# A change to a kernel

A Trainium2 kernel in raw Bass. Each change is traced through the code before it is run; then its result is given, and at the end why.

## The kernel

This version passes the check below. Parts that the changes do not touch are left out, as marked.

~~~python
import itertools
import math
from contextlib import ExitStack
import numpy as np
import concourse.bass as bass
from concourse import mybir
from concourse.alu_op_type import AluOpType as ALU
F32 = mybir.dt.float32
F32R = mybir.dt.float32r
BF16 = mybir.dt.bfloat16
INT8, INT32 = (mybir.dt.int8, mybir.dt.int32)
ACT = mybir.ActivationFunctionType
AX = mybir.AxisListType
P = 128
B, S, DIM = (16, 512, 256)
TT = S // P
DC = DIM // P
HEADS, DH = (16, 64)
PAIRS = HEADS // 2
PW = 2 * DH
WS = 128
NW = S // WS
HD = HEADS * DH
HC = HD // P
HID = 1024
FC = HID // P
RANK = 16
# ... lines 28 to 38 left out
def due(count):
    return not isinstance(count, int) or count > 0
def flat(t):
    return t[:, :, :].rearrange('p t n -> p (t n)')
def halves(t, k):
    return t[:, 2 * k:2 * k + 2, :].rearrange('p t n -> p (t n)')
class Norm:
    def __init__(self, nc, name, mem):
        self.sems = semaphores(nc, name, 'st_dve', 'var_dve', 'rstd_pool', 'shift_pool', 'y_act', 'gate')
        self.half = mem['half']
# ... lines 49 to 54 left out
    def stats(self, e, unit, rows, tiles=range(TT)):
# ... lines 56 to 58 left out
        if tiles[-1] == TT - 1:
# ... lines 60 to 69 left out
            e.tensor_scalar(self.ve[:, :], self.mv[:, :, 1], LN_EPS, None, ALU.add).then_inc(g['var_dve'], 1)
    def rstd(self, e, unit):
        g = self.sems
        e.wait_ge(g['var_dve'], unit + 1)
        if due(unit):
            e.wait_ge(g['y_act'], unit)
        e.tensor_tensor(self.rs[:, :], self.ve[:, :], self.half[:, 0:TT], ALU.pow).then_inc(g['rstd_pool'], 1)
        e.wait_ge(g['rstd_pool'], unit + 1)
        e.tensor_tensor(self.shift[:, :], self.minus[:, :], self.rs[:, :], ALU.mult).then_inc(g['shift_pool'], 1)
# ... lines 79 to 87 left out
def setup_attention(nc, io, mem):
# ... lines 89 to 96 left out
    with nc.Block() as block:
        @block.sync
        def _(e):
            for c in range(DC):
                e.dma_start(stages[c], io['wqkv0'][:, c, :]).then_inc(arrived[c], 16)
            e.dma_start(mem['ident'][:, :], io['ident']).then_inc(s['late'], 16)
            e.dma_start(mem['wo'][:, :, :], io['wo0'].rearrange('(c p) n -> p c n', p=P)).then_inc(s['late'], 16)
            e.wait_ge(s['late'], 32)
        @block.scalar
        def _(e):
# ... lines 107 to 109 left out
            for c in range(DC):
                e.wait_ge(arrived[c], 16)
                e.activation(mem['whi'][:, c, :], stages[c], ACT.Copy).then_inc(s['hi_act'], 1)
            e.wait_ge(s['load'], 16 * len(loads))
        @block.gpsimd
        def _(e):
            e.memset(mem['mask'][:, :], 0.0).then_inc(s['zero'], 1)
            e.memset(mem['half'][:, :], -0.5).then_inc(s['zero'], 1)
# ... lines 118 to 141 left out
def run_attention(nc, io, mem, psum):
# ... lines 143 to 150 left out
    ident, wo, qT, kT, v, ot = (mem['ident'], mem['wo'], mem['qT'], mem['kT'], mem['v'], mem['ot'])
    sm, ex, pt, nm, rs, rc = (mem['sm'], mem['ex'], mem['pt'], mem['nm'], mem['rs'], mem['rc'])
    ra, rb, qr, sq, ss, rl, rn = (mem[k] for k in ('ra', 'rb', 'qr', 'sq', 'ss', 'rl', 'rn'))
    def span(w):
        lo, hi = (max(0, w - 1), min(NW - 1, w + 1))
        return lo, hi, (hi - lo + 1) * WS
    def rows(h):
# ... lines 158 to 215 left out
    def pe_k_transpose(e, m, par):
        e.wait_ge(g['qt_dve'], m + 1)
# ... lines 218 to 221 left out
    def pe_scores(e, i, m, par, w):
        if w == 0:
            e.wait_ge(g['kt_act'], m + 1)
        for j in range(2):
            lo, hi, width = span(w + j)
# ... lines 227 to 230 left out
            for h in range(2):
                e.matmul(SC[j][h][:, 0:width], qT[par][rows(h), (w + j) * WS:(w + j + 1) * WS],
                    kT[par][rows(h), lo * WS:(hi + 1) * WS], start=True, stop=True).then_inc(g['sc_pe'], 1)
    def pe_transpose_weights(e, i, w, h, follows):
        lo, hi, width = span(w)
# ... lines 236 to 243 left out
    def pe_values(e, n, p):
        e.wait_ge(g['pt_act'], NW * n + NW)
        e.wait_ge(g['pt_dve'], NW * n + NW)
        for w in range(NW):
            lo, hi, width = span(w)
# ... lines 249 to 261 left out
    def pe_half(e, at):
        n, p, u, i, w = (at.pair, at.p, at.u, at.window, at.w)
        seq, pair = (at.b + (p + 2) // PAIRS, (p + 2) % PAIRS)
# ... lines 265 to 321 left out
    def act_x(e, seq, k):
        e.wait_ge(g['xt_pe'], 2 * seq + k + 1)
        e.activation(token_half(xhi, k), QK[:, :].rearrange('p (c n) -> p c n', c=DC),
            ACT.Copy).then_inc(g['xh_act'], 1)
    def act_project(e, m, p, t):
        e.wait_ge(g['pj_pe'], TT * m + t + 1)
        e.activation(v[p % 4][:, t, :], PJ[t % 2][:, 2 * PW:3 * PW], ACT.Copy)
        e.activation(sq[:, t, :], PJ[t % 2][:, 0:2 * PW], ACT.Square).then_inc(g['sq_act'], 1)
    def act_norms(e, m, par):
        e.wait_ge(g['ss_dve'], m + 1)
        e.activation(rl[:, :], ss[:, 1, :], ACT.Ln).then_inc(g['rl_act'], 1)
        e.wait_ge(g['rl_act'], m + 1)
        e.activation(rn[:, par, :], rl[:, :], ACT.Exp, scale=-0.5).then_inc(g['rn_act'], 1)
    def act_k_evacuate(e, m, par):
        e.wait_ge(g['kt_pe'], m + 1)
        e.activation(kT[par][:, :], QK[:, :], ACT.Copy).then_inc(g['kt_act'], 1)
    def act_exp(e, i, w, h):
        lo, hi, width = span(w)
# ... lines 340 to 342 left out
    def act_evacuate_weights(e, i, w):
        lo, hi, width = span(w)
        e.wait_ge(g['t_pe'], 2 * i + 1)
        e.activation(pt[0][w][:, 0:width], TP[:, 0:width], ACT.Copy).then_inc(g['pt_act'], 1)
    def act_o_evacuate(e, n, p):
        e.wait_ge(g['pv_pe'], n + 1)
        e.activation(ot[:, p, :], QK[:, :], ACT.Copy).then_inc(g['ot_act'], 1)
    def act_next_weights(e, k):
        e.wait_ge(w1_in[k % 2], 16 * (k // 2 + 1))
        e.activation(w1_hi[:, w1_columns(k)], w1_raw[k % 2], ACT.Copy).then_inc(g['w1_act'], 1)
# ... lines 353 to 397 left out
    def dve_x(e, seq, k):
        e.wait_ge(g['xh_act'], 2 * seq + k + 1)
        e.tensor_tensor(token_half(xlo, k), QK[:, :].rearrange('p (c n) -> p c n', c=DC),
            token_half(xhi, k).bitcast(F32), ALU.subtract).then_inc(g['xl_dve'], 1)
    def dve_rotate(e, m, t):
# ... lines 403 to 407 left out
        half = 'p (h s d) -> p h s d'
# ... lines 409 to 411 left out
    def dve_norms(e, m):
        e.wait_ge(g['sq_act'], TT * m + TT)
        e.tensor_reduce(ss[:, 0, :], sq[:, :, :].rearrange('p t (h d) -> p (t h) d', d=DH), AX.X,
            ALU.add).then_inc(g['raw_dve'], 1)
        e.wait_ge(g['raw_dve'], m + 1)
        e.tensor_scalar(ss[:, 1, :], ss[:, 0, :], NORM_FLOOR ** 2, None, ALU.max).then_inc(g['ss_dve'], 1)
    def dve_q_evacuate(e, m, par):
        e.wait_ge(g['qt_pe'], m + 1)
        e.tensor_copy(qT[par][:, :], QK[:, :]).then_inc(g['qt_dve'], 1)
    def dve_mask_max(e, i, par, w, h):
        lo, hi, width = span(w)
# ... lines 423 to 434 left out
    def dve_evacuate_weights(e, i, w):
        lo, hi, width = span(w)
        e.wait_ge(g['t_pe'], 2 * i + 2)
        e.tensor_copy(pt[1][w][:, 0:width], TPS[1][:, 0:width]).then_inc(g['pt_dve'], 1)
    def dve_residual(e, seq, k):
# ... lines 440 to 444 left out
        e.tensor_tensor(halves(mem['res'], k), QK[:, :], halves(mem['xres'], k), ALU.add).then_inc(g['op_dve'], 1)
# ... lines 446 to 497 left out
    def pool_rotate(e, m, par, t):
        e.wait_ge(g['rot_dve'], TT * m + t + 1)
        e.tensor_tensor(qr[par][:, t, :], ra[:, t % 2, :], rb[:, t % 2, :], ALU.add).then_inc(g['rot_pool'], 1)
    def pool_k_norm(e, m, par):
# ... lines 502 to 504 left out
        factor = rn[:, par, :].rearrange('p (t h) -> p t h', t=TT)[:, :, 2:4]
        e.tensor_tensor(keys, keys, factor.unsqueeze(3).to_broadcast([P, TT, 2, DH]),
            ALU.mult).then_inc(g['kn_pool'], 1)
    def pool_softmax(e, i, w):
        lo, hi, width = span(w)
        e.wait_ge(g['rc_dve'], i + 1)
        e.sem_inc(g['gate'], 1)
        for h in range(2):
            row = ex[h][w][:, 0:width]
            e.tensor_scalar(row, row, 0.0, rc[:, w, h:h + 1], ALU.add, ALU.mult).then_inc(g['exn_pool'], 1)
    def pool_next_weights(e, k):
        e.wait_ge(g['w1_act'], k + 1)
        e.tensor_tensor(w1_lo[:, w1_columns(k)], w1_raw[k % 2], w1_hi[:, w1_columns(k)].bitcast(F32),
            ALU.subtract).then_inc(g['w1_pool'], 1)
    def pool_half(e, at):
# ... lines 520 to 530 left out
        if at.at(1, 0) and not at.first:
            norm.rstd(e, at.b - 1)
        if w1_piece(at) is not None:
            pool_next_weights(e, w1_piece(at))
    x_tiles = io['x'].rearrange('(b t p) d -> b p t d', t=TT, p=P)
    y_tiles = io['y1'].rearrange('(b t p) d -> b p t d', t=TT, p=P)
    def tile(tiles, i):
        return tiles[i] if isinstance(i, int) else tiles[bass.ds(i, 1)].rearrange('a p t d -> p (a t) d')
    with nc.Block() as block:
        @block.sync
        def _(e):
# ... lines 542 to 560 left out
            raw = io['wqkv1'][:, DC:3 * DC, :].rearrange('p k n -> p (k n)')
# ... lines 562 to 571 left out
        def _(e):
# ... lines 573 to 580 left out
            norm.rstd(e, B - 1)
# ... lines 582 to 635 left out
def attention_memory(nc, stack, shared):
    def sb(name, shape, dt=F32):
        return stack.enter_context(nc.sbuf_tensor('a_' + name, shape, dt))
    mem = {k: sb(k, v) for k, v in dict(q_scale=[P, DH], k_scale=[P, DH], wo=[P, HC, DIM],
        ot=[P, PAIRS, S], mask=[P, 3 * WS], half=[P, TT * 4], cos=[P, TT,
            2 * PW], sin=[P, TT,
        2 * PW], xin=[P, TT, DIM], xres=[P, TT, DIM], res=[P, TT, DIM], ra=[P, 2, 2 * PW], rb=[P, 2, 2 * PW],
        sq=[P, TT, 2 * PW], ss=[P, 2, TT * 4], rl=[P, TT * 4], rn=[P, 2, TT * 4], nm=[P, NW, 2], rs=[P, NW, 2],
        rc=[P, NW, 2], **Norm.buffers('ln1')).items()}
    mem['whi'], mem['wlo'] = (sb(k, [P, DC, 3 * HD], F32R) for k in ('whi', 'wlo'))
    mem['xhi'], mem['xlo'] = (sb(k, [P, DC, S], F32R) for k in ('xhi', 'xlo'))
    for k in ('qT', 'kT'):
        mem[k] = [sb(f'{k}{i}', [P, S]) for i in range(2)]
    mem['qr'] = [sb(f'qr{i}', [P, TT, 2 * PW]) for i in range(2)]
    mem['v'] = [sb(f'v{i}', [P, TT, PW]) for i in range(4)]
    mem['weights'] = sb('pt', [P, 2 * NW * 3 * WS])
    pt = mem['weights'][:, :].rearrange('p (h w n) -> p h w n', h=2, w=NW)
    mem['pt'] = [[pt[:, h, w, :] for w in range(NW)] for h in range(2)]
    for k, n in dict(sm=2, ex=4).items():
        mem[k] = [[sb(f'{k}{h}{i}', [P, 3 * WS]) for i in range(n)] for h in range(2)]
    mem.update(shared)
    mem['trig'] = flat(mem['res']).rearrange('p (t k d) -> p t k d', t=TT, k=4)
    return mem
def attention_psum(nc, stack):
    def ps(name):
        return stack.enter_context(nc.psum_tensor(name, [P, 512], F32))
    return {'sc': [[ps(f'sc{j}{h}') for h in range(2)] for j in range(2)], 'tp': ps('tp'),
        'pj': [ps('pj0'), ps('pj1')],
        'qk': ps('qk')}
def run_layers(nc, io, mem, psum):
    K_BANK, V_BANK, Q_BANK = psum['a']
# ... lines 667 to 679 stand in the diff
    FIRST, LAST = (-3, B + 2)
    def inside(s):
        return 0 <= s < B
    def kv_unit(b, c):
        return (b + 1, c - 1) if c else (b, HC - 1)
    def at_unit(b, c):
        return (b, c - 1) if c else (b - 1, HC - 1)
    def out_unit(b, c):
        return (b, c - 2) if c >= 2 else (b - 1, HC - 2 + c)
    def square_unit(b, c):
        return (b - 2, c - 1) if c else (b - 3, FC - 1)
    down_unit = square_unit
    def y2_rows(s):
        return mem['y2'][s % 4]
    def y3_rows(s):
        return mem['y3'][s % 3]
    def row_pair(name):
        return mem[name][:, :].unsqueeze(1).to_broadcast([P, 2, DIM])
# ... lines 698 to 701 left out
    fc_rows, fc_less, fc_tern = (mem[k] for k in ('fc_rows', 'fc_less', 'fc_tern'))
    proj_rows, proj_less, proj_tern = (mem[k] for k in ('proj_rows', 'proj_less', 'proj_tern'))
    st, fc_t = (mem['wst'], mem['fc_t'])
# ... lines 705 to 709 left out
    def dve_begin(e):
# ... lines 711 to 714 left out
        link(e, e.tensor_scalar(xs[:, 0:1], mem['top'][:, 1:2], 1.0 / INT_MAX, SCALE_FLOOR, ALU.mult, ALU.max))
        link(e, e.reciprocal(xs[:, 1:2], xs[:, 0:1]))
    def dve_int8_weights(e):
        e.wait_ge(i['int8'], 16)
        e.tensor_copy(flat(mem['w8']), flat(mem['w8raw']).bitcast(INT8)).then_inc(w['ready_dve'], 1)
    def dve_biases(e):
        e.wait_ge(i['bias'], 16 * 4)
        for name in ('q', 'k'):
            e.tensor_scalar(mem['nb' + name][:, :], mem['b' + name][:, :], -1.0, None, ALU.mult)
            last = e.tensor_scalar(mem['one_b' + name][:, :], mem['b' + name][:, :], 1.0, None, ALU.add)
        last.then_inc(w['ready_dve'], 1)
        e.wait_ge(w['ready_dve'], 2)
    def dve_scales(e, count, n):
        link(e, e.tensor_scalar(st[:, 1, 0:count], st[:, 0, 0:count], 1.0 / n, SCALE_FLOOR, ALU.mult, ALU.max))
        e.tensor_scalar(st[:, 2, 0:count], st[:, 1, 0:count], 0.5, None, ALU.mult)
        link(e, e.tensor_scalar(st[:, 3, 0:count], st[:, 1, 0:count], -0.5, None, ALU.mult))
    def dve_fc_scales(e):
        e.wait_ge(i['fc'], 32)
        for h in range(2):
            last = e.tensor_reduce(st[:, 0, 4 * h:4 * h + 4], fc_rows[h], AX.X, ALU.add,
                apply_absolute_value=True)
        link(e, last)
        dve_scales(e, FC, DIM)
    def dve_fc_less(e):
        for c in range(FC):
            last = e.tensor_scalar(fc_less[c // 4][:, c % 4, :], fc_rows[c // 4][:, c % 4, :], st[:, 3, c:c + 1],
                None, ALU.is_lt)
        link(e, last)
    def dve_fc_tern(e, h):
        for c in range(4):
            last = e.scalar_tensor_tensor(fc_tern[h][:, c, :], fc_rows[h][:, c, :],
                st[:, 2, 4 * h + c:4 * h + c + 1],
                fc_less[h][:, c, :], ALU.is_gt, ALU.subtract)
        link(e, last)
    def dve_fc_difference(e):
        for h in range(2):
            last = e.tensor_tensor(fc_less[h], fc_tern[h], fc_rows[h], ALU.subtract)
        link(e, last)
    def dve_fc_sum(e):
        for h in range(2):
            last = e.tensor_tensor(fc_less[h], fc_less[h], fc_rows[h], ALU.add)
        last.then_inc(w['sum_dve'], 1)
        e.wait_ge(w['sum_dve'], 1)
    def dve_fc_scaled(e):
        for c in range(FC):
            last = e.tensor_scalar(fc_tern[c // 4][:, c % 4, :], fc_less[c // 4][:, c % 4, :], st[:, 1, c:c + 1],
                None, ALU.mult)
        last.then_inc(w['tern_dve'], 1)
    def dve_rank(e):
        for k in range(2):
            e.wait_ge(w['bu_pe'], k + 1)
            e.tensor_copy(mem['bu'][:, k * 512:(k + 1) * 512], O[k][0:RANK, :]).then_inc(w['bu_dve'], 1)
    def dve_fc_rank(e, c):
        e.wait_ge(i['rank'], 16 * 4)
        e.wait_ge(w['tr_act'], 4)
        for k in range(2):
            e.wait_ge(w['lr_pe'], 2 * c + k + 1)
            part = fc_t[c][:, k * 512:(k + 1) * 512]
            e.scalar_tensor_tensor(part, D[k][:, :], mem['gate'][:, 0:1], part, ALU.mult,
                ALU.add).then_inc(w['lr_dve'], 1)
    def dve_fc_low(e, c):
        for k in range(2):
            cols = slice(k * 512, (k + 1) * 512)
            e.wait_ge(w['fhi_act'], 2 * c + k + 1)
            last = e.tensor_tensor(mem['flo'][:, c, cols], fc_t[c][:, cols], mem['fhi'][:, c, cols].bitcast(F32),
                ALU.subtract)
        if c == DC - 1:
            last.then_inc(w['ready_dve'], 1)
    def dve_proj_scales(e):
        e.wait_ge(i['proj'], 32)
        for c in range(DC):
            last = e.tensor_reduce(st[:, 0, c:c + 1], proj_rows[c], AX.X, ALU.add, apply_absolute_value=True)
        link(e, last)
        dve_scales(e, DC, HID)
    def dve_proj_less(e):
        e.wait_ge(w['tr_pe'], 4)
        for c in range(DC):
            last = e.tensor_scalar(proj_less[c], proj_rows[c], st[:, 3, c:c + 1], None, ALU.is_lt)
        link(e, last)
    def dve_proj_tern(e):
        for c in range(DC):
            last = e.scalar_tensor_tensor(proj_tern[c], proj_rows[c], st[:, 2, c:c + 1], proj_less[c], ALU.is_gt,
                ALU.subtract)
        last.then_inc(w['tern_dve'], 1)
        e.wait_ge(w['set_pool'], 1)
        for c in range(DC):
            last = e.tensor_scalar(mem['diag'][:, c * P:(c + 1) * P], ident[:, :], st[:, 1, c:c + 1], None,
                ALU.mult)
        last.then_inc(w['diag_dve'], 1)
    def dve_weights(e, b, c):
        if (b, c) == (-2, 0):
            dve_int8_weights(e)
            dve_biases(e)
        if (b, c) == (-2, 5):
            dve_fc_scales(e)
        if (b, c) == (-1, 0):
            dve_fc_less(e)
        if (b, c) in ((-1, 1), (-1, 2)):
# ... lines 813 to 823 stand in the diff
            dve_fc_low(e, c - 1)
        if (b, c) == (0, 3):
            dve_proj_scales(e)
        if (b, c) == (0, 4):
            dve_proj_less(e)
        if (b, c) == (0, 5):
            dve_proj_tern(e)
# ... lines 831 to 833 left out
    def pe_fc_transpose(e, n):
        t, h = divmod(n, 2)
        e.wait_ge(w['tern_dve'], 1)
        if due(n - 1):
            e.wait_ge(w['tr_act'], n - 1)
        for c in range(4):
            last = e.transpose(D[n % 2][:, c * P:(c + 1) * P], fc_tern[h][:, c, t * P:(t + 1) * P], ident[:, :])
        last.then_inc(w['tr_pe'], 1)
    def pe_rank(e):
        e.wait_ge(i['rank'], 16 * 4)
        for k in range(2):
            e.matmul(O[k][0:RANK, :], mem['fb'], mem['u_t'][:, k * 512:(k + 1) * 512], start=True,
                stop=True).then_inc(w['bu_pe'], 1)
    def pe_fc_rank(e, c):
        e.wait_ge(w['bu_dve'], 2)
        e.wait_ge(w['tr_act'], 4)
        if c:
            e.wait_ge(w['lr_dve'], 2)
        for k in range(2):
            e.matmul(D[k][:, :], mem['v'][:, c * P:(c + 1) * P], mem['bu'][:, k * 512:(k + 1) * 512], start=True,
                stop=True).then_inc(w['lr_pe'], 1)
    def pe_proj_transpose(e, n):
        e.wait_ge(w['tern_dve'], 2)
        if n < 2:
            e.wait_ge(w['lr_dve'], 4)
        else:
            e.wait_ge(w['tr_act'], 4 + n - 1)
        for k, (t, c) in enumerate(itertools.product(range(2), range(2))):
            last = e.transpose(D[n % 2][:, k * P:(k + 1) * P], proj_tern[c][:, (2 * n + t) * P:(2 * n + t + 1) * P],
                ident[:, :])
        last.then_inc(w['tr_pe'], 1)
    def pe_proj_scales(e):
        e.wait_ge(w['tr_act'], 7)
        e.wait_ge(w['diag_dve'], 1)
        e.matmul(D[0][:, 0:DIM], mem['ones'], mem['diag'], start=True, stop=True).then_inc(w['psc_pe'], 1)
# ... lines 869 to 881 left out
    def act_fc_rows(e, n):
        t, h = divmod(n, 2)
        e.wait_ge(w['tr_pe'], n + 1)
        e.activation(fc_t[t][:, h * 512:(h + 1) * 512], D[n % 2][:, :], ACT.Copy).then_inc(w['tr_act'], 1)
    def act_fc_high(e, c):
        for k in range(2):
            e.wait_ge(w['lr_dve'], 2 * c + k + 1)
            cols = slice(k * 512, (k + 1) * 512)
            e.activation(mem['fhi'][:, c, cols], fc_t[c][:, cols], ACT.Copy).then_inc(w['fhi_act'], 1)
    def act_proj_rows(e, n):
        e.wait_ge(w['tr_pe'], 4 + n + 1)
        e.activation(halves(mem['proj_t'], n), D[n % 2][:, :], ACT.Copy).then_inc(w['tr_act'], 1)
    def query_columns(b, c):
        return ((c - 1) // 2, slice((c - 1) % 2 * 512,
            ((c - 1) % 2 + 1) * 512)) if b == -1 and 1 <= c <= 4 else None
    def act_query_weights(e, c, cols):
        e.wait_ge(i['wq'], 32)
# ... lines 899 to 904 stand in the diff
            for n in (2 * (c - 6), 2 * (c - 6) + 1):
                act_fc_rows(e, n)
        if (b, c) in ((0, 0), (0, 1)):
            act_fc_high(e, c)
        if (b, c) in ((0, 6), (0, 7)):
            for n in (2 * (c - 6), 2 * (c - 6) + 1):
                act_proj_rows(e, n)
        if (b, c) == (0, 7):
            e.wait_ge(w['psc_pe'], 1)
            e.activation(mem['psc'][:, :], D[0][:, 0:DIM], ACT.Copy).then_inc(w['tr_act'], 1)
    def pool_query_weights(e, c, cols, n):
# ... lines 916 to 921 stand in the diff
        e.memset(mem['unround'][:, :], -ROUND)
        e.memset(mem['half'][:, :], -0.5)
        e.memset(mem['ones'], 1.0).then_inc(w['set_pool'], 1)
        e.wait_ge(w['set_pool'], 1)
    def pe_rows_transpose(e, dst, src, c, identity):
        for t in range(TT):
            last = e.transpose(dst[:, t * P:(t + 1) * P], src[:, t, c * P:(c + 1) * P], identity)
        return last
    def pe_split_product(e, bank, hi, lo, xhi, xlo, col):
        parts = [(a, x, c) for c in range(DC) for a, x in ((hi, xhi), (hi, xlo), (lo, xhi))]
        for k, (a, x, c) in enumerate(parts):
# ... lines 933 to 935 left out
    def pe_chunk(e, which, bank, s, c):
        if which == 'q':
            hi, lo = (mem['wq_hi'], mem['wq_lo'])
        else:
            hi, lo = (mem[k][:, 'kv'.index(which), :, :] for k in ('w1_hi', 'w1_lo'))
        return pe_split_product(e, bank, hi, lo, mem['y2hi'][s % 2],
            mem['y2lo'][s % 2], c)
    def pe_round_transpose(e, s):
        e.wait_ge(g['xr_act'], s + 1)
        if due(s):
            e.wait_ge(g['y2l_dve'], 2 * s)
        for c in range(DC):
            last = pe_rows_transpose(e, T16[:, c * S:(c + 1) * S], mem['xi'], c, mem['ident16'][:, :])
        last.then_inc(g['xi_pe'], 1)
    def pe_int8(e, s, k):
# ... lines 951 to 956 left out
        for t in (2 * k, 2 * k + 1):
            for c in range(DC):
                last = e.matmul(T[:, t % 2 * DIM:(t % 2 + 1) * DIM], mem['xi_t'][:, c, t * P:(t + 1) * P],
                    mem['w8'][:, c, :], start=c == 0, stop=c == DC - 1)
        last.then_inc(g['f0_pe'], 1)
    def pe_y2(e, s, c):
        if c == 0:
            e.wait_ge(n2.sems['y_act'], s + 1)
            if due(s - 2):
# ... lines 966 to 969 left out
    def pe_y3(e, s, c):
        if c:
            e.wait_ge(g['y3l_dve'], 2 * s + 1)
        else:
            e.wait_ge(n3.sems['y_act'], s + 1)
# ... lines 975 to 981 left out
    def pe_k(e, s, c):
        if c == 0:
            e.wait_ge(g['y2l_dve'], 2 * s + 2)
        if due(HC * s + c):
            e.wait_ge(g['ku_dve'], HC * s + c)
        pe_chunk(e, 'k', K_BANK, s, c).then_inc(g['k_pe'], 1)
    def pe_v(e, s, c):
        if inside(s - 3):
            e.wait_ge(g['sq_dve'], FC * (s - 3) + c + 1)
        elif due(HC * s + c):
            e.wait_ge(g['v_dve'], HC * s + c)
        pe_chunk(e, 'v', V_BANK, s, c).then_inc(g['v_pe'], 1)
    def pe_q(e, s, c):
        if (s, c) == (0, 0):
            e.wait_ge(w['wq_pool'], 4)
        if due(HC * s + c):
            e.wait_ge(g['qu_dve'], HC * s + c)
        pe_chunk(e, 'q', Q_BANK, s, c).then_inc(g['q_pe'], 1)
    def pe_rows_product(e, banks, parts, c):
        for t in range(TT):
            bank = banks[t // 2]
            for k, (xt, weight) in enumerate(parts):
                last = e.matmul(bank[:, t % 2 * DIM:(t % 2 + 1) * DIM], xt[:, t * P:(t + 1) * P], weight[:, c, :],
                    start=c == 0 and t % 2 == 0 and k == 0, stop=c == HC - 1 and k == len(parts) - 1,
# ... lines 1006 to 1018 stand in the diff
        if (s, c) == (0, 0):
            e.wait_ge(w['ready_dve'], 3)
        if inside(kv_unit(s + 2, c)[0]):
            e.wait_ge(g['v_dve'], HC * (s + 3) + c)
        elif due(FC * s + c):
            e.wait_ge(g['sq_dve'], FC * s + c)
        pe_split_product(e, V_BANK, mem['fhi'], mem['flo'], mem['y3hi'], mem['y3lo'], c).then_inc(g['h_pe'], 1)
    def pe_down(e, s, c):
# ... lines 1027 to 1029 left out
        if c == 0 and due(s):
            e.wait_ge(g['p_dve'], 2 * s)
        parts = [(mem['rhi'][c % 2], mem['proj_t']), (mem['rlo'][c % 2], mem['proj_t'])]
        pe_rows_product(e, D, parts, c).then_inc(g['d_pe'], 1)
# ... lines 1034 to 1059 left out
    def act_high(e, pe, out, dst, s, c):
        e.wait_ge(g[pe], 2 * s + c + 1)
        e.activation(dst[:, c, :], T[:, :], ACT.Copy).then_inc(g[out], 1)
    def act_round(e, s):
        e.wait_ge(g['qf_dve'], 2 * s + 2)
        if due(s):
            e.wait_ge(g['xi_pe'], s)
        e.activation(flat(mem['xi']), flat(mem['qf']), ACT.Identity,
            bias=mem['unround'][:, 0:1]).then_inc(g['xr_act'], 1)
    def act_round_transposed(e, s):
        e.wait_ge(g['xi_pe'], s + 1)
        if due(s):
            e.wait_ge(g['f0_pe'], 2 * s)
        e.activation(flat(mem['xi_t']), T16, ACT.Copy).then_inc(g['xi_act'], 1)
    def act_negative_exp(e, bank, buf, c, bias, part, out, event):
        e.activation(buf, bank[:, :], ACT.Relu, bias=mem[bias][:, c:c + 1], scale=-1.0).then_inc(g[part], 1)
        e.wait_ge(g[part], event + 1)
        e.activation(buf, buf, ACT.Exp, scale=-1.0).then_inc(g[out], 1)
    def act_k(e, s, c):
        if (s, c) == (0, 0):
            e.wait_ge(w['ready_dve'], 2)
        e.wait_ge(g['k_pe'], HC * s + c + 1)
# ... lines 1082 to 1104 stand in the diff
        if due(n - 1):
            e.wait_ge(g['d_pe'], n - 1)
        e.activation(mem['rhi'][c % 2], mem['sq'][c % 2], ACT.Copy).then_inc(g['rh_act'], 1)
    def act_gelu(e, s, k):
        e.wait_ge(g['o_dve'], 2 * s + k + 1)
        e.activation(mem['g1'][:, k, :], mem['gx'][:, k, :], ACT.Square).then_inc(g['gs_act'], 1)
    def act_gelu_gate(e, s, k):
        e.wait_ge(g['gc_dve'], 2 * (2 * s + k) + 2)
        t = mem['g2'][:, k, :]
        e.activation(t, t, ACT.Exp, scale=-2.0 * GELU_C).then_inc(g['gl_act'], 1)
        e.wait_ge(g['gl_act'], 2 * (2 * s + k) + 1)
        e.activation(t, t, ACT.Ln, bias=1.0).then_inc(g['gl_act'], 1)
        e.wait_ge(g['gl_act'], 2 * (2 * s + k) + 2)
        e.activation(t, t, ACT.Exp, scale=-1.0).then_inc(g['gz_act'], 1)
    def act_step(e, b, c):
        kv, at, square = (kv_unit(b, c), at_unit(b, c), square_unit(b, c))
        if inside(square[0]):
            act_square_high(e, *square)
# ... lines 1123 to 1126 left out
        if c == 7 and inside(b - 1):
            n3.apply(e, b - 1, y3_rows(b - 1))
# ... lines 1129 to 1154 left out
    def dve_round(e, s):
        e.wait_ge(g['y_in'], 16 * (s + 1))
        if due(s):
            e.wait_ge(g['xr_act'], s)
        q, y = (flat(mem['qf']), flat(mem['y1']))
        e.tensor_scalar(q, y, xs[:, 1:2], INT_MIN, ALU.mult, ALU.max).then_inc(g['qf_dve'], 1)
        e.wait_ge(g['qf_dve'], 2 * s + 1)
        e.tensor_scalar(q, q, INT_MAX, ROUND, ALU.min, ALU.add).then_inc(g['qf_dve'], 1)
    def dve_int8_scale(e, s, k):
        e.wait_ge(g['f0_pe'], 2 * s + k + 1)
        if (s, k) == (0, 0):
            e.wait_ge(i['rows'], 32)
        if k == 0 and due(s - 3):
            e.wait_ge(g['y3_pool'], 2 * (s - 3))
        e.scalar_tensor_tensor(tile_pair(y2_rows(s), k), bank_rows(T), xs[:, 0:1], row_pair('ws'), ALU.mult,
            ALU.mult).then_inc(g['f0_dve'], 1)
    def dve_low(e, act, out, dst, hi, s, c):
        e.wait_ge(g[act], 2 * s + c + 1)
# ... lines 1173 to 1185 stand in the diff
        ks, kb, inv, cc = (mem['su'][:, s % 2, :], *(mem[k][:, :] for k in ('kb', 'ki', 'cc')))
        e.reciprocal(inv, ks)
        e.tensor_tensor(kb, ks, mem['bv'][:, :], ALU.mult).then_inc(g['kv_dve'], 1)
        e.wait_ge(g['kv_dve'], 4 * s + 1)
        e.tensor_tensor(kb, kb, mem['kv'][:, :], ALU.add).then_inc(g['kv_dve'], 1)
        e.wait_ge(g['kv_dve'], 4 * s + 2)
        e.tensor_tensor(cc, kb, inv, ALU.mult).then_inc(g['kv_dve'], 1)
        e.wait_ge(g['kv_dve'], 4 * s + 3)
        e.tensor_scalar(mem['nc'][:, :], cc, -1.0, None, ALU.mult).then_inc(g['kv_dve'], 1)
    def dve_at(e, s, c):
        n = HC * s + c
        e.wait_ge(g['qz_act'], n + 1)
        if c == 0:
# ... lines 1199 to 1226 stand in the diff
        e.wait_ge(g['gb_pool'], 2 * s + k + 1)
        t = mem['g2'][:, k, :]
        e.tensor_tensor(t, mem['g1'][:, k, :], mem['gx'][:, k, :], ALU.mult).then_inc(g['gc_dve'], 1)
        e.wait_ge(g['gc_dve'], 2 * (2 * s + k) + 1)
        e.tensor_scalar(t, t, -25.0, None, ALU.max).then_inc(g['gc_dve'], 1)
    def dve_gelu(e, s, k):
        e.wait_ge(g['gz_act'], 2 * s + k + 1)
        e.tensor_tensor(mem['g1'][:, k, :], mem['g2'][:, k, :], mem['gx'][:, k, :], ALU.mult).then_inc(g['gm_dve'],
            1)
    def dve_down(e, s, k):
        e.wait_ge(g['d_pe'], FC * s + FC)
        if k == 0 and due(s):
            e.wait_ge(g['y4_pool'], 2 * s)
        e.tensor_tensor(bank_rows(mem['dn'][:, k, :]), bank_rows(D[k]), row_pair('psc'),
            ALU.mult).then_inc(g['p_dve'], 1)
    def dve_stats(e, norm, added, s, rows):
        e.wait_ge(g[added], 2 * s + 2)
        norm.stats(e, s, rows)
    def dve_step(e, b, c):
        kv, at = (kv_unit(b, c), at_unit(b, c))
# ... lines 1247 to 1256 left out
        if c == 4 and inside(b - 3):
            dve_stats(e, n4, 'y4_pool', b - 3, y3_rows(b - 3))
        if c == 5 and inside(b - 1):
            dve_gelu(e, b - 1, 1)
        if c == 6 and inside(b - 1):
            dve_stats(e, n3, 'y3_pool', b - 1, y3_rows(b - 1))
# ... lines 1263 to 1289 left out
    def pool_bias(e, s):
        e.wait_ge(g['y_in'], 16 * (s + 1))
        if s == 0:
            e.wait_ge(i['rows'], 32)
        e.wait_ge(g['qf_dve'], 2 * s + 1)
        e.tensor_tensor(mem['y1'][:, :, :], mem['y1'][:, :, :],
            mem['bias'][:, :].unsqueeze(1).to_broadcast([P, TT, DIM]), ALU.add).then_inc(g['yb_pool'], 1)
    def pool_int8_sum(e, s, k):
        e.wait_ge(g['f0_dve'], 2 * s + k + 1)
        e.wait_ge(g['yb_pool'], s + 1)
        rows = halves(y2_rows(s), k)
        e.tensor_tensor(rows, rows, halves(mem['y1'], k), ALU.add).then_inc(g['s2_pool'], 1)
    def pool_gelu_inner(e, s, k):
        e.wait_ge(g['gs_act'], 2 * s + k + 1)
        e.tensor_scalar(mem['g1'][:, k, :], mem['g1'][:, k, :], GELU_A, 1.0, ALU.mult,
            ALU.add).then_inc(g['gb_pool'], 1)
    def pool_gelu_sum(e, s, k):
        e.wait_ge(g['gm_dve'], 2 * s + k + 1)
        if k == 0 and due(s - 2):
            e.wait_ge(g['y_out'], 16 * (s - 2))
        e.tensor_tensor(halves(y3_rows(s), k), mem['g1'][:, k, :], halves(y2_rows(s), k),
            ALU.add).then_inc(g['y3_pool'], 1)
    def pool_down_sum(e, s, k):
# ... lines 1313 to 1318 stand in the diff
        if due(n - 1):
            e.wait_ge(g['d_pe'], n - 1)
# ... lines 1321 to 1327 stand in the diff
            pool_bias(e, b + 2)
# ... lines 1329 to 1337 stand in the diff
            n4.rstd(e, b - 3)
# ... lines 1339 to 1348 stand in the diff
        for b in range(FIRST, LAST + 1):
            for c in range(HC):
                step(e, b, c)
    y1 = io['y1'].rearrange('(b t p) d -> b p t d', t=TT, p=P)
    out = io['out'].rearrange('(b t p) d -> b p t d', t=TT, p=P)
    with nc.Block() as block:
        @block.sync
        def _(e):
            e.dma_start(mem['y1'][:, :, :], y1[1]).then_inc(g['y_in'], 16)
            e.dma_start(mem['w8raw'][:, :, :], io['w8'].rearrange('(c p) n -> p c n', p=P)).then_inc(i['int8'], 16)
            for name in ('ws', 'bias'):
                e.dma_start(mem[name][:, :], broadcast_rows(io[name], DIM)).then_inc(i['rows'], 16)
            fc_tiles = io['w_fc'].rearrange('(h c p) n -> h p c n', h=2, p=P)
            proj_tiles = io['w_proj'].rearrange('(c p) n -> c p n', p=P)
            for c in range(DC):
                e.dma_start(mem['wq_raw'][c], io['wqkv1'][:, c, :]).then_inc(i['wq'], 16)
            for h in range(2):
                e.dma_start(fc_rows[h], fc_tiles[h]).then_inc(i['fc'], 16)
            for b in range(FIRST, LAST + 1):
                if b == -1:
                    e.wait_ge(w['sum_dve'], 1)
                    for c in range(DC):
                        e.dma_start(proj_rows[c], proj_tiles[c]).then_inc(i['proj'], 16)
                if inside(b + 3) and b > FIRST:
                    e.wait_ge(g['s2_pool'], 2 * (b + 3))
                    e.dma_start(mem['y1'][:, :, :], y1[b + 4]).then_inc(g['y_in'], 16)
                if inside(b - 3):
                    e.wait_ge(n4.sems['y_act'], b - 2)
                    if due(b - 3):
# ... lines 1378 to 1383 left out
            pool_begin(e)
            all_steps(e, pool_step)
        @block.scalar
        def _(e):
            for dst, src in ((mem['bq'][:, :], io['bq']), (mem['bk'][:, :], io['bk']), (mem['bv'][:, :], io['bv']),
                (mem['bo'][:, :], broadcast_rows(io['bo'], DIM))):
                e.dma_start(dst, src).then_inc(i['bias'], 16)
# ... lines 1391 to 1397 stand in the diff
        def _(e):
            dve_begin(e)
            all_steps(e, dve_step)
        @block.tensor
        def _(e):
            pe_begin(e)
            all_steps(e, pe_step)
# ... lines 1405 to 1412 stand in the diff
        **Norm.buffers('ln4')).items()}
    mem['wq_hi'], mem['wq_lo'] = (sb(k, [P, DC, HD], F32R) for k in ('wq_hi', 'wq_lo'))
    mem['fhi'], mem['flo'] = (sb(k, [P, DC, HID], F32R) for k in ('fhi', 'flo'))
    mem['proj_t'] = sb('proj_t', [P, FC, DIM], F32R)
    for k, n in dict(y2=4, y3=3).items():
        mem[k] = [sb(f'{k}_{i}', [P, TT, DIM]) for i in range(n)]
# ... lines 1419 to 1446 stand in the diff
    def ps(name):
        return stack.enter_context(nc.psum_tensor(name, [P, 512], F32))
    return {'a': [ps(k) for k in ('k', 'v_up', 'q')], 'o': [ps('out0'), ps('out1')],
        'd': [ps('down0'), ps('down1')], 't': ps('t')}
def build(nc, io):
    with ExitStack() as both:
        shared = {k: both.enter_context(nc.sbuf_tensor('s_' + k, v, F32)) for k,
            v in dict(amax=[P, TT * B], ident=[P,
            P]).items()}
        for k in ('w1_hi', 'w1_lo'):
            shared[k] = both.enter_context(nc.sbuf_tensor('s_' + k, [P, 2, DC, HD], F32R))
        with ExitStack() as stack:
            mem, psum = (attention_memory(nc, stack, shared), attention_psum(nc, stack))
            setup_attention(nc, io, mem)
            run_attention(nc, io, mem, psum)
        with ExitStack() as stack:
            mem, psum = (layers_memory(nc, stack, shared), layers_psum(nc, stack))
            run_layers(nc, io, mem, psum)
# ... lines 1465 to 1467 left out
def rotary_tables():
    inv_freq = (1.0 / 10000.0 ** (np.arange(0, DH, 2, dtype=np.float32) / DH)).astype(np.float32)
    n = np.arange(S)[:, None]
# ... lines 1471 to 1479 left out
def chunk_bias(v):
    return np.ascontiguousarray(v.reshape(HC, P).T)
def kernel(**inputs):
    import concourse.bacc as bacc
    from concourse.bass_utils import run_bass_kernel_spmd
    a = {k: np.asarray(v) for k, v in inputs.items()}
    arrays = {'x': a['L0_attn_x'].reshape(B * S, DIM), 'wqkv0': pair_columns(a['L0_attn_w_qkv']),
# ... lines 1487 to 1489 left out
        'ws': a['L0_ffn_weight_scale'].reshape(DIM), 'bias': a['L0_ffn_bias'],
        'wqkv1': chunk_columns([a['L1_attn_wq'], a['L1_attn_wk'], a['L1_attn_wv']]),
        'bq': chunk_bias(a['L1_attn_bq']), 'bk': chunk_bias(a['L1_attn_bk']), 'bv': chunk_bias(a['L1_attn_bv']),
        'wo1': a['L1_attn_wo'].reshape(HD, DIM), 'bo': a['L1_attn_bo'], 'fast_b': a['L1_ffn_fast_b'],
        'w_fc': a['L1_ffn_w_fc'], 'w_proj': a['L1_ffn_w_proj'], 'u_t': np.ascontiguousarray(a['L1_ffn_u'].T),
        'v': a['L1_ffn_v'], 'gate': a['L1_ffn_gate'].reshape(1, 1)}
    nc = bacc.Bacc('TRN2', target_bir_lowering=False, num_devices=1)
    io = {k: nc.dram_tensor(k, v.shape, mybir.dt.from_np(v.dtype), kind='ExternalInput').ap() for k,
        v in arrays.items()}
    io['y1'] = nc.dram_tensor('y1', ((B + 1) * S, DIM), F32, kind='Internal').ap()
    io['out'] = nc.dram_tensor('out', (B * S, DIM), F32, kind='ExternalOutput').ap()
    build(nc, io)
    result = run_bass_kernel_spmd(nc, [arrays], core_ids=[0])
    return result.results[0]['out'].reshape(B, S, DIM)
~~~

## The check

Each version is built for the chip and then run in the instruction-level simulator with its race detector on. The run must end, and the outputs must be finite and agree with the reference within bounds. A version can fail by a data race, a semaphore race, a deadlock, NaN or inf, wrong values, a read of memory that it has not written, or a refusal by the build. The simulator fills memory that was never written with NaN and refuses most reads of bytes that still belong to an earlier tile.

## Change 1, to the kernel above

~~~diff
--- before.py
+++ after.py
@@ -667,13 +667,13 @@
     O, D, T = (psum['o'], psum['d'], psum['t'])
     g = semaphores(nc, 'lay', 'y_in', 'qf_dve', 'xr_act', 'xi_pe', 'xi_act', 'f0_pe', 'f0_dve', 'yb_pool',
         's2_pool', 'y2_pe', 'y2h_act', 'y2l_dve', 'k_pe', 'v_pe', 'q_pe', 'h_pe', 'kr_act', 'ke_act', 'ku_dve',
-        'v_dve', 'kv_dve', 'qr_act', 'qe_act', 'qt_dve', 'qu_dve', 'ql_act', 'qz_act', 'at_dve', 'o_pe', 'o_dve',
+        'v_dve', 'kv_dve', 'qr_act', 'qe_act', 'qt_dve', 'qu_dve', 'ql_act', 'qz_act', 'at_dve', 'al_pool', 'o_pe', 'o_dve',
         'gs_act', 'gb_pool', 'gc_dve', 'gl_act', 'gz_act', 'gm_dve', 'y3_pool', 'y3_pe', 'y3h_act', 'y3l_dve',
         'r_act', 'sq_dve', 'rh_act', 'rl_pool', 'd_pe', 'p_dve', 'y4_pool', 'y_out')
     i = semaphores(nc, 'in', 'int8', 'rows', 'fc', 'bias', 'rank', 'proj', 'wo', 'wq')
     w = semaphores(nc, 'wts', 'set_pool', 'top_dve', 'top_pe', 'xs_dve', 'chain', 'ready_dve', 'tern_dve', 'tr_pe',
         'tr_act', 'bu_pe',
-        'bu_dve', 'lr_pe', 'lr_dve', 'fhi_act', 'diag_dve', 'psc_pe', 'wq_act', 'wq_pool', 'sum_dve')
+        'bu_dve', 'lr_pe', 'lr_dve', 'fhi_act', 'diag_dve', 'psc_pe', 'wq_act', 'wq_pool', 'wo_act', 'wo_pool', 'sum_dve')
     n2, n3, n4 = (Norm(nc, name, mem) for name in ('ln2', 'ln3', 'ln4'))
     ident, xs = (mem['ident'], mem['xs'])
     T16 = T[:, :].bitcast(BF16)
@@ -813,11 +813,12 @@
             dve_fc_tern(e, c - 1)
         if (b, c) == (-1, 3):
             dve_fc_difference(e)
-            dve_rank(e)
         if (b, c) == (-1, 4):
             dve_fc_sum(e)
         if (b, c) == (-1, 5):
             dve_fc_scaled(e)
+        if (b, c) == (-1, 6):
+            dve_rank(e)
         if (b, c) in ((0, 0), (0, 1)):
             dve_fc_rank(e, c)
         if (b, c) in ((0, 1), (0, 2)):
@@ -899,6 +900,8 @@
         e.activation(mem['wq_hi'][:, c, cols], mem['wq_raw'][c][:, cols], ACT.Copy).then_inc(w['wq_act'],
             1)
     def act_weights(e, b, c):
+        if out_weights_piece(b, c) is not None:
+            act_out_weights(e, out_weights_piece(b, c))
         if query_columns(b, c):
             act_query_weights(e, *query_columns(b, c))
         if (b, c) in ((-1, 6), (-1, 7)):
@@ -916,6 +919,19 @@
         e.wait_ge(w['wq_act'], n)
         e.tensor_tensor(mem['wq_lo'][:, c, cols], mem['wq_raw'][c][:, cols], mem['wq_hi'][:, c, cols].bitcast(F32),
             ALU.subtract).then_inc(w['wq_pool'], 1)
+    def out_weights_piece(b, c):
+        steps = ((-2, 7), (-1, 0), (-1, 5), (-1, 6))
+        return steps.index((b, c)) if (b, c) in steps else None
+    def out_columns(name, n):
+        rows = mem[name] if name == 'wo_raw' else mem[name][:, :, :]
+        return rows.rearrange('p c n -> p (c n)')[:, n * 512:(n + 1) * 512]
+    def act_out_weights(e, n):
+        e.wait_ge(i['wo'], 16)
+        e.activation(out_columns('wo_hi', n), out_columns('wo_raw', n), ACT.Copy).then_inc(w['wo_act'], 1)
+    def pool_out_weights(e, n):
+        e.wait_ge(w['wo_act'], n + 1)
+        e.tensor_tensor(out_columns('wo_lo', n), out_columns('wo_raw', n), out_columns('wo_hi', n).bitcast(F32),
+            ALU.subtract).then_inc(w['wo_pool'], 1)
     def pool_begin(e):
         e.memset(mem['eps'][:, :], LIN_EPS)
         e.memset(mem['ln_eps'][:, :], math.log(LIN_EPS))
@@ -1006,13 +1022,15 @@
                     skip_group_check=True)
         return last
     def pe_out(e, s, c):
-        e.wait_ge(g['at_dve'], HC * s + c + 1)
+        e.wait_ge(g['al_pool'], HC * s + c + 1)
         if (s, c) == (0, 0):
-            e.wait_ge(i['wo'], 16)
+            e.wait_ge(w['wo_pool'], 4)
             e.wait_ge(w['bu_dve'], 2)
         if c == 0 and due(s):
             e.wait_ge(g['o_dve'], 2 * s)
-        pe_rows_product(e, O, [(mem['at'][c % 2], mem['wo'])], c).then_inc(g['o_pe'], 1)
+        hi, lo = (mem['ahi'][c % 2], mem['alo'][c % 2])
+        pe_rows_product(e, O, [(hi, mem['wo_hi']), (lo, mem['wo_hi']), (hi, mem['wo_lo'])], c).then_inc(g['o_pe'],
+            1)
     def pe_up(e, s, c):
         if c == 0:
             e.wait_ge(g['y3l_dve'], 2 * s + 2)
@@ -1082,23 +1100,25 @@
         act_negative_exp(e, K_BANK, mem['ek'], c, 'nbk', 'kr_act', 'ke_act', HC * s + c)
     def act_q(e, s, c):
         e.wait_ge(g['q_pe'], HC * s + c + 1)
+        if (s, c) == (0, 0):
+            e.wait_ge(w['wo_pool'], 4)
         act_negative_exp(e, Q_BANK, mem['eq'], c, 'nbq', 'qr_act', 'qe_act', HC * s + c)
     def act_q_inverse(e, s, c):
         n = HC * s + c
         e.wait_ge(g['qu_dve'], n + 1)
-        if due(n - 1):
-            e.wait_ge(g['at_dve'], n - 1)
-        z = mem['z'][c % 2]
-        e.activation(z, mem['uq'][c % 2], ACT.Ln, bias=mem['eps'][:, 0:1],
+        if due(n):
+            e.wait_ge(g['at_dve'], n)
+        z = mem['z']
+        e.activation(z, mem['uq'], ACT.Ln, bias=mem['eps'][:, 0:1],
             scale=mem['su'][:, s % 2, c:c + 1]).then_inc(g['ql_act'], 1)
         e.wait_ge(g['ql_act'], n + 1)
         e.activation(z, z, ACT.Exp, bias=mem['ln_eps'][:, 0:1], scale=-1.0).then_inc(g['qz_act'], 1)
     def act_relu(e, s, c):
         n = FC * s + c
         e.wait_ge(g['h_pe'], n + 1)
-        if due(n - 1):
-            e.wait_ge(g['sq_dve'], n - 1)
-        e.activation(mem['r'][c % 2], V_BANK[:, :], ACT.Relu).then_inc(g['r_act'], 1)
+        if due(n):
+            e.wait_ge(g['sq_dve'], n)
+        e.activation(mem['r'], V_BANK[:, :], ACT.Relu).then_inc(g['r_act'], 1)
     def act_square_high(e, s, c):
         n = FC * s + c
         e.wait_ge(g['sq_dve'], n + 1)
@@ -1173,13 +1193,15 @@
         e.tensor_tensor(dst[:, c, :], T[:, :], hi[:, c, :].bitcast(F32), ALU.subtract).then_inc(g[out], 1)
     def dve_k(e, s, c):
         e.wait_ge(g['ke_act'], HC * s + c + 1)
-        e.scalar_tensor_tensor(mem['uk'][c % 2], K_BANK[:, :], mem['one_bk'][:, c:c + 1], mem['ek'], ALU.add,
+        if due(HC * s + c):
+            e.wait_ge(g['v_dve'], HC * s + c)
+        e.scalar_tensor_tensor(mem['uk'], K_BANK[:, :], mem['one_bk'][:, c:c + 1], mem['ek'], ALU.add,
             ALU.max,
             accum_out=mem['su'][:, s % 2, c:c + 1]).then_inc(g['ku_dve'], 1)
     def dve_v(e, s, c):
         e.wait_ge(g['ku_dve'], HC * s + c + 1)
         e.wait_ge(g['v_pe'], HC * s + c + 1)
-        e.scalar_tensor_tensor(mem['uk'][c % 2], mem['uk'][c % 2], 1.0, V_BANK[:, :], ALU.mult, ALU.mult,
+        e.scalar_tensor_tensor(mem['uk'], mem['uk'], 1.0, V_BANK[:, :], ALU.mult, ALU.mult,
             accum_out=mem['kv'][:, c:c + 1]).then_inc(g['v_dve'], 1)
     def dve_sums(e, s):
         e.wait_ge(g['v_dve'], HC * s + HC)
@@ -1199,28 +1221,33 @@
             e.wait_ge(g['kv_dve'], 4 * s + 4)
         if due(n - 1):
             e.wait_ge(g['o_pe'], n - 1)
-        e.tensor_scalar(mem['at'][c % 2], mem['z'][c % 2], mem['nc'][:, c:c + 1], mem['cc'][:, c:c + 1], ALU.mult,
-            ALU.add).then_inc(g['at_dve'], 1)
+        factor, term = (mem['nc'][:, c:c + 1], mem['cc'][:, c:c + 1])
+        e.tensor_scalar(mem['ahi'][c % 2], mem['z'], factor, term, ALU.mult, ALU.add)
+        if due(n):
+            e.wait_ge(g['al_pool'], n)
+        e.tensor_scalar(mem['at'], mem['z'], factor, term, ALU.mult, ALU.add).then_inc(g['at_dve'], 1)
     def dve_q(e, s, c):
         n = HC * s + c
         e.wait_ge(g['qe_act'], n + 1)
         e.tensor_scalar(mem['eq'], mem['eq'], -1.0, 1.0, ALU.add, ALU.add).then_inc(g['qt_dve'], 1)
         e.wait_ge(g['qt_dve'], n + 1)
-        if due(n - 1):
-            e.wait_ge(g['ql_act'], n - 1)
-        e.scalar_tensor_tensor(mem['uq'][c % 2], Q_BANK[:, :], mem['one_bq'][:, c:c + 1], mem['eq'], ALU.add,
+        if due(n):
+            e.wait_ge(g['ql_act'], n)
+        e.scalar_tensor_tensor(mem['uq'], Q_BANK[:, :], mem['one_bq'][:, c:c + 1], mem['eq'], ALU.add,
             ALU.max).then_inc(g['qu_dve'], 1)
     def dve_square(e, s, c):
         n = FC * s + c
         e.wait_ge(g['r_act'], n + 1)
         if due(n - 1):
             e.wait_ge(g['rl_pool'], n - 1)
-        e.scalar_tensor_tensor(mem['sq'][c % 2], V_BANK[:, :], 0.0, mem['r'][c % 2], ALU.max,
+        e.scalar_tensor_tensor(mem['sq'][c % 2], V_BANK[:, :], 0.0, mem['r'], ALU.max,
             ALU.mult).then_inc(g['sq_dve'], 1)
     def dve_out_bias(e, s, k):
         e.wait_ge(g['o_pe'], HC * s + HC)
         if k == 0 and due(s):
             e.wait_ge(g['gm_dve'], 2 * s)
+        if k == 0 and due(s - 1):
+            e.wait_ge(g['y4_pool'], 2 * (s - 1))
         e.tensor_tensor(bank_rows(mem['gx'][:, k, :]), bank_rows(O[k]), row_pair('bo'),
             ALU.add).then_inc(g['o_dve'], 1)
     def dve_gelu_inner(e, s, k):
@@ -1313,6 +1340,13 @@
         e.wait_ge(g['p_dve'], 2 * s + k + 1)
         rows = halves(y3_rows(s), k)
         e.tensor_tensor(rows, rows, mem['dn'][:, k, :], ALU.add).then_inc(g['y4_pool'], 1)
+    def pool_at_low(e, s, c):
+        n = HC * s + c
+        e.wait_ge(g['at_dve'], n + 1)
+        if due(n - 1):
+            e.wait_ge(g['o_pe'], n - 1)
+        e.tensor_tensor(mem['alo'][c % 2], mem['at'], mem['ahi'][c % 2].bitcast(F32),
+            ALU.subtract).then_inc(g['al_pool'], 1)
     def pool_square_low(e, s, c):
         n = FC * s + c
         e.wait_ge(g['rh_act'], n + 1)
@@ -1321,7 +1355,7 @@
         e.tensor_tensor(mem['rlo'][c % 2], mem['sq'][c % 2], mem['rhi'][c % 2].bitcast(F32),
             ALU.subtract).then_inc(g['rl_pool'], 1)
     def pool_step(e, b, c):
-        square = square_unit(b, c)
+        square, at = (square_unit(b, c), at_unit(b, c))
         if inside(square[0]):
             pool_square_low(e, *square)
         if c == 0 and inside(b + 2):
@@ -1329,9 +1363,6 @@
         if c == 1 and inside(b - 3):
             for k in range(2):
                 pool_down_sum(e, b - 3, k)
-        if c == 2 and inside(b - 1):
-            for k in range(2):
-                pool_gelu_inner(e, b - 1, k)
         if c in (3, 4) and inside(b + 2):
             pool_int8_sum(e, b + 2, c - 3)
         if c == 4 and inside(b - 3):
@@ -1339,10 +1370,17 @@
         if c == 5 and inside(b - 1):
             for k in range(2):
                 pool_gelu_sum(e, b - 1, k)
+        if c == 6 and inside(b - 1):
+            n3.rstd(e, b - 1)
+        if inside(at[0]):
+            pool_at_low(e, *at)
+        if c == 2 and inside(b - 1):
+            for k in range(2):
+                pool_gelu_inner(e, b - 1, k)
         if c == 5 and inside(b + 2):
             n2.rstd(e, b + 2)
-        if c == 6 and inside(b - 1):
-            n3.rstd(e, b - 1)
+        if out_weights_piece(b, c) is not None:
+            pool_out_weights(e, out_weights_piece(b, c))
         if query_columns(b, c):
             pool_query_weights(e, *query_columns(b, c), c)
     def all_steps(e, step):
@@ -1391,7 +1429,7 @@
             for dst, src in ((mem['u_t'], io['u_t']), (mem['v'], io['v']), (mem['fb'], io['fast_b']),
                 (mem['gate'][:, :], io['gate'].to_broadcast([P, 1]))):
                 e.dma_start(dst, src).then_inc(i['rank'], 16)
-            e.dma_start(mem['wo'][:, :, :], io['wo1'].rearrange('(c p) n -> p c n', p=P)).then_inc(i['wo'], 16)
+            e.dma_start(mem['wo_raw'], io['wo1'].rearrange('(c p) n -> p c n', p=P)).then_inc(i['wo'], 16)
             e.wait_ge(w['set_pool'], 1)
             all_steps(e, act_step)
         @block.vector
@@ -1405,8 +1443,8 @@
 def layers_memory(nc, stack, shared):
     def sb(name, shape, dt=F32):
         return stack.enter_context(nc.sbuf_tensor('b_' + name, shape, dt))
-    mem = {k: sb(k, v) for k, v in dict(wo=[P, HC, DIM], ring=[P, 16, S], y1=[P, TT, DIM], qf=[P, TT, DIM], ws=[P,
-        DIM], bo=[P, DIM], bias=[P, DIM], psc=[P, DIM], g1=[P, 2, S], g2=[P, 2, S], dn=[P, 2, S], half=[P, TT],
+    mem = {k: sb(k, v) for k, v in dict(ring=[P, 11, S], y1=[P, TT, DIM], qf=[P, TT, DIM], ws=[P,
+        DIM], bo=[P, DIM], bias=[P, DIM], psc=[P, DIM], g1=[P, 2, S], g2=[P, 2, S], half=[P, TT],
         eps=[P, 1], ln_eps=[P, 1], unround=[P, 1], xs=[P, 2], top=[P, 2], gate=[P, 1], wst=[P, 4, FC], nbq=[P, HC],
         nbk=[P, HC], bq=[P, HC], bk=[P, HC], one_bq=[P, HC], one_bk=[P, HC], bv=[P, HC], su=[P, 2, HC], kv=[P, HC],
         kb=[P, HC], ki=[P, HC], cc=[P, HC], nc=[P, HC], **Norm.buffers('ln2'), **Norm.buffers('ln3'),
@@ -1419,28 +1457,30 @@
     for k in ('y2hi', 'y2lo'):
         mem[k] = [sb(f'{k}{i}', [P, DC, S], F32R) for i in range(2)]
     mem['y3hi'], mem['y3lo'] = (sb(k, [P, DC, S], F32R) for k in ('y3hi', 'y3lo'))
-    for k in ('rhi', 'rlo'):
+    for k in ('rhi', 'rlo', 'ahi', 'alo'):
         mem[k] = [sb(f'{k}{i}', [P, S], F32R)[:, :] for i in range(2)]
+    mem['wo_hi'], mem['wo_lo'] = (sb(k, [P, HC, DIM], F32R) for k in ('wo_hi', 'wo_lo'))
     mem['w8raw'] = sb('w8raw', [P, DC, DIM // 4], INT32)
     mem['w8'], mem['ident16'] = (sb('w8', [P, DC, DIM], BF16), sb('ident16', [P, P], BF16))
     mem['xi'], mem['xi_t'] = (sb('xi', [P, TT, DIM], BF16), sb('xi_t', [P, DC, S], BF16))
     ring = mem['ring']
-    for i, k in enumerate(('at', 'z', 'r', 'sq', 'uq', 'uk')):
-        mem[k] = [ring[:, 2 * i + j, :] for j in range(2)]
-    mem['ek'], mem['eq'] = (ring[:, i, :] for i in (12, 13))
-    mem['gx'] = ring[:, 14:16, :]
-    def four_rows(t):
-        return flat(t).rearrange('p (c n) -> p c n', n=DIM)
-    g1, g2, dn, y3 = (mem[k] for k in ('g1', 'g2', 'dn', 'y3'))
-    mem['fc_rows'], mem['fc_less'], mem['fc_tern'] = ([four_rows(t) for t in pair] for pair in (y3[0:2], (g1, g2),
-        (dn, y3[2])))
-    mem['proj_rows'], mem['proj_less'], mem['proj_tern'] = ([flat(t) for t in pair] for pair in (y3[0:2],
-        (dn, y3[2]),
-        (g1, g2)))
-    mem['fc_t'], mem['wq_raw'] = ([flat(t) for t in pair] for pair in ((g1, g2), mem['y2'][2:4]))
-    mem['u_t'], mem['bu'] = (ring[0:RANK, k:k + 2, :].rearrange('p t n -> p (t n)') for k in (4, 6))
-    mem['v'], mem['fb'] = (ring[0:RANK, 15, DIM:2 * DIM], ring[0:RANK, 14, P:P + RANK])
-    mem['ones'], mem['diag'] = (ring[:, 14, 0:P], ring[:, 15, 0:DIM])
+    for i, k in enumerate(('at', 'z', 'uq', 'eq', 'r')):
+        mem[k] = ring[:, i, :]
+    mem['sq'] = [ring[:, i, :] for i in (5, 6)]
+    mem['uk'], mem['ek'] = (ring[:, i, :] for i in (7, 8))
+    mem['gx'] = mem['dn'] = ring[:, 9:11, :]
+    def two_slots(i):
+        return ring[:, i:i + 2, :].rearrange('p t n -> p (t n)')
+    y2, y3 = ([flat(t) for t in mem[k]] for k in ('y2', 'y3'))
+    first, second, third = (y3[0:2], [flat(mem['g1']), flat(mem['g2'])], [two_slots(5), y3[2]])
+    for k, pair in dict(rows=first, less=second, tern=third).items():
+        mem['fc_' + k] = [t.rearrange('p (c n) -> p c n', n=DIM) for t in pair]
+    mem['proj_rows'], mem['proj_less'], mem['proj_tern'] = (first, third, second)
+    mem['fc_t'], mem['wq_raw'] = (second, y2[2:4])
+    mem['wo_raw'] = ring[:, 0:4, :].rearrange('p t (a n) -> p (t a) n', a=2)
+    mem['u_t'], mem['bu'], mem['v'] = (two_slots(9)[0:RANK, :], y2[3][0:RANK, :], mem['psc'][0:RANK, :])
+    mem['ones'], mem['diag'], mem['fb'] = (mem['r'][:, 0:P], mem['r'][:, P:3 * P],
+        mem['r'][0:RANK, 3 * P:3 * P + RANK])
     mem.update(shared)
     return mem
 def layers_psum(nc, stack):
~~~

### Trace

1. The diff in order.
   - Semaphores `al_pool`, `wo_act`, `wo_pool` are added.
   - `dve_rank` moves from (-1,3) to (-1,6).
   - `out_weights_piece`, `act_out_weights` and `pool_out_weights` split `wo_raw` into `wo_hi`/`wo_lo`.
   - `pe_out` uses three f32r products and waits on `al_pool` and `wo_pool`.
   - `act_q` gains a first-unit wait. `z`, `uq`, `r`, `uk` and `at` become single buffers with tighter waits.
   - `dve_at` writes `ahi[c%2]` and `at`; `pool_at_low` writes `alo[c%2]`.
   - `dve_out_bias` waits on `y4_pool`, as `gx` and `dn` become one region.
   - `pool_step` is reordered.
   - `ring` shrinks from 16 to 11 slots, and setup buffers get new homes.

2. Space.
   - Out: `wo` 8 KiB, five ring slots 10 KiB, `dn` 4 KiB. In: `ahi`/`alo` 8 KiB, `wo_hi`/`wo_lo` 16 KiB. Growth is 2 KiB.
   - Bytes: ring 22528; y1 and qf 8192; four rows 4096; g1 and g2 8192; small fields about 620; wq 16384; fhi/flo 16384; proj_t 8192; y2 16384; y3 12288; y2hi/lo 16384; y3hi/lo 8192; rhi, rlo, ahi, alo 16384; wo 16384; the int8 group 5888; shared 33536.
   - The sum is about 210030, plus three hidden `Norm.buffers` of a few hundred bytes each.
   - The Trainium skill's SBUF page gives about 208 KiB usable, 212992. It fits, with over 1 KiB left if those buffers are that small.

3. Ring map: at 0, z 1, uq 2, eq 3, r 4, sq 5-6, uk 7, ek 8, gx/dn 9-10. All eleven slots are used. `wo_raw` is slots 0-3, 4*512 = 8*256, the right shape. Four pieces of 512 columns cover all 2048.

4. Does a steady-state write hit `wo_raw` before Pool's last read at (-1,6)?
   - `act_q(0,0)` is the first to write eq, behind `wait_ge(w['wo_pool'], 4)`.
   - uq follows `qe_act`, z follows `qu_dve`, at follows `qz_act`; all descend from that wait.
   - Pool reaches count 4 from `wo_act` 4, which ACT issues at (-1,6), before (0,0). The DMA is on ACT's own queue and piece 0 waits `i['wo']` 16. Closed, with no cycle.

5. Setup aliases on slot 4.
   - ones is 0:128, diag 128:384, fb 384:400; none overlap.
   - `act_relu` first writes r at b=2. ACT has passed `psc_pe` at (0,7) by then, and `lr_dve` covers `pe_rank`.
   - `u_t` is in slots 9-10, first overwritten by `dve_out_bias(0)`, after DVE waited `bu_pe` 2.
   - `v` is in psc, written at (0,7) after `psc_pe`, which PE issues after `pe_fc_rank`.
   - `fc_tern[0]` and `proj_less[0]` are in slots 5-6, free until `dve_square` at b=2. Closed.

6. `bu` is now `y2[3][0:16]`, and `wq_raw[1]` is `y2[3]` too.
   - Chunk 1 is read by ACT and Pool at (-1,3) and (-1,4). `dve_rank` at (-1,6) waits only on `bu_pe`. Is its write ordered after Pool's read?
   - `s2_pool` does not prove it: `pool_int8_sum(1,1)` precedes the query piece in Pool's step 4.
   - `n2.rstd(1)` at Pool step (-1,5) follows that piece. Its count leads through the norm's `y_act` 2, `pe_y2(1,0)`, `y2h_act` and `dve_low(1,0)` to DVE, or to `bu_pe` if PE runs `pe_y2` before `pe_rank`.
   - The steps of `dve_low` and `pe_rank` are left out. The move by three steps is consistent with this chain, but the printed lines leave it partly open.
   - Later, `y2_rows(3)` is written at b=1, after `lr_pe`. That end closes.

7. `dve_at` with n = HC*s+c.
   - n=0: no waits on older units. ahi[0], then at, count 1; Pool writes alo[0], `al_pool` 1; `pe_out` waits 1.
   - n=2: `o_pe` >= 1 means unit 0 has left ahi[0]. `al_pool` >= 2 frees the single `at`. n=127 asks `o_pe` 126 and `al_pool` 127.
   - The ahi write carries no increment; the next instruction on the same queue does. The PSUM page of the Trainium skill calls VectorE strict FIFO, so the `at` completion stands for both.
   - alo waits `o_pe` n-1, which frees its slot. GpSimd touches only SBUF here.

8. Single buffers.
   - z: ACT waits `at_dve` n, so unit n-1 is consumed.
   - uq: DVE waits `ql_act` n.
   - r: `act_relu` waits `sq_dve` n.
   - uk is DVE-only; `dve_k(n)` waits `v_dve` n, met if `dve_v(n-1)` precedes it. That order is left out, though `kv` is one unit per step.
   - Could z and uq form a loop? `dve_q(n)` needs inverse n-1, which needs `dve_at(n-2)`, a DVE step earlier. None.

9. gx over dn.
   - `dve_out_bias(b-1)` waits `y4_pool` 2*(b-2), so units 0 to b-3 are summed and dn(b-3) is free. At s=2 it asks 2, unit 0.
   - The other direction: `dve_down` follows DVE's own `dve_gelu` reads, and between them `dve_stats` for n3 waits `y3_pool`, which Pool's `pool_gelu_sum` raises only after waiting `gm_dve`. ACT's Square read is covered by `gs_act`, `gb_pool` and `dve_gelu_inner`.
   - Does out_bias precede `dve_down(b-3)` on DVE, a cycle? PE ends down at c=0 and out at c=1, and Pool sums at c=1 but runs gelu_inner at c=2. The pipeline places down first; the exact lines are left out.

10. Pool order.
   - At c=2, at_low(b,1) precedes gelu_inner, so a DVE step 2 doing at before out_bias does not stall.
   - At c=5, gelu_sum precedes at_low(b,4), while DVE's step 5 needs only al(b,3).
   - At c=6, `n3.rstd` needs DVE stats, and `dve_at(b,5)` needs only al(b,4). No loop shows.

11. `pe_out` numerics: hi*hi + lo*hi + hi*lo, all F32R. The first matmul at t even clears the bank; t odd then overwrites cleared columns and later parts add, which matches the PSUM page of the Trainium skill on `first_mm`. Values should tighten.

12. No printed line gives a fault. The riskiest access is `bu` over `wq_raw[1]`, closed by the `n2.rstd(1)` chain if its DVE end precedes `dve_rank`. Next is the `y4_pool` wait in `dve_out_bias`, which leans on unseen step order. The forecast is a pass.

Verdict before the run: it passes the check (chance of passing: 77 in 100).

### Result

The version failed with a data race.

~~~text
RaceCondition: Single-core race (core 0)
WRITE(b_y2_3) without proper synchronization with prior op READ(b_y2_3) which is Pool instruction #1733, but this WRITE is only synchronized with Pool instructions through #1732.
Prior Instruction I-11958 :  PL TensorTensor wait:S[wts_wq_act]>=4 out=[dt.float32r@b_wq_lo_set+1536:[[2048, 128], [1, 512]]] in=[dt.float32@b_y2_3_set+512:[[1024, 128], [1, 512]], dt.float32@b_wq_hi_set+1536:[[2048, 128], [1, 512]]] op=AluOpType.subtract  update:S[wts_wq_pool]++1
Current Instruction I-16643 : DVE TensorCopy wait:S[wts_bu_pe]>=2 out=[dt.float32@b_y2_3_set+512:[[1024, 16], [1, 512]]] in=[dt.float32@out1_set:[[512, 16], [1, 512]]]  update:S[wts_bu_dve]++1
~~~

## Trying a fix

Step 6 raised this access but took the `n2.rstd(1)` chain as its likely cover. The message's Pool read, #1733, is `pool_query_weights` at (-1,4): chunk 1, columns 512:1024, `wq_act` >= 4. The DVE write, I-16643, is `dve_rank` with k=1, which waits only for `bu_pe` >= 2. Placing `bu` in `y2[3]`, also `wq_raw[1]`, set it off; moving `dve_rank` to (-1,6) orders nothing across queues. DVE is ordered only through #1732, likely `pool_int8_sum(1,1)`. Pool's fourth query piece raises `wq_pool` to 4 and each piece waited for ACT's read, so that count frees both halves. Waiting once at the head of `dve_rank` keeps the new memory layout. The `wo_raw` alias already has such a wait in `act_q`.

~~~diff
--- before.py
+++ after.py
@@ -762,4 +762,5 @@
         last.then_inc(w['tern_dve'], 1)
     def dve_rank(e):
+        e.wait_ge(w['wq_pool'], 4)
         for k in range(2):
             e.wait_ge(w['bu_pe'], k + 1)
~~~

The wait orders both `bu` copies after every Pool and, through `wq_act`, ACT read of `wq_raw[1]`. Pool reaches count 4 at (-1,4), two steps before `dve_rank`, and the printed inputs of that step need no `bu_dve`, so no cycle shows. No bytes are added. The remaining risk is a later fault that this early stop hid, such as the shared `gx` and `dn`, whose step order is left out; the printed waits there balance. Chance of passing: 88 in 100.

The patched version passed the check.

The run confirms that the wait closes the reported race, and that nothing it had hidden fails the check; the patched version was not run on a chip. It cures the fault and keeps the new layout. Count 4 also holds back the `k` = 0 copy, which needs only piece 3, so that copy's overlap with piece 4 is given up. That moving `dve_rank` "orders nothing across queues" was put too strongly. The move adds no wait, but it puts the copies behind the waits of the VectorE steps it passed; the message shows that none of those reached Pool's fourth piece.

## Why change 1 failed

A write must be ordered after the last read of its bytes by another engine; being ordered after that engine's previous instruction is one too few. The rule comes from the message and the code. The Trainium skill's overview adds that unsynced concurrent access is a real hazard: a chip could spoil `wq_lo` (not run). Before the change `bu` lay in ring slots 6 and 7, apart from `wq_raw`.

The trace in hindsight. Step 6 asked the right question and saw that `s2_pool` proves nothing for piece 4. It then leaned on "`n2.rstd(1)` at Pool step (-1,5) follows that piece" and took "The move by three steps is consistent with this chain" as support. That the chain reaches VectorE before (-1,6) was never shown.

The printed code made it doubtful. `kv_unit(0, 1)` is (1,0), so `pe_k(1, 0)`, which needs `y2l_dve` 4, is due only at (0,1). Nothing printed requires the `dve_low` for unit 1 by (-1,6). `dve_rank` had no `wq_pool` wait, and the only printed one was in `pe_q` at (0,0).

Step 12 named this access as riskiest, yet called it closed under a condition it had not met. Its "No printed line gives a fault" also treated a missing order as no fault: the printed lines gave two accesses to the same bytes and no wait between them. The patched version passed with the aliases of steps 4, 5 and 9 unchanged, so the check found no fault in them.

To carry over. When a change moves a buffer onto memory that another engine reads, find what orders the new write after the last such read. It may be a wait on the writer's queue for a count that includes that read, or a chain of waits through other engines. An increment issued earlier on that reader's queue does not cover it, and a later one helps only if the write is provably ordered after it, directly or through such a chain.
